# A change to a kernel

A Trainium2 kernel in Tile for eight cores. Each change is traced through the code before it is run; then its result is given, and at the end why.

## The inputs

From the reference program:

~~~python
kernel_name = 'mk_xattn_seq_d1_seqx_r4_4a12cb'
~~~

The reference program's inputs, by name, type and shape, before any split over the cores:

~~~text
x: bfloat16 [4, 512, 320]
ctx_2048: bfloat16 [4, 512, 512]
fside_Bx4x4_0: bfloat16 [4, 4, 4]
L0_xattn_w_q: bfloat16 [320, 320]
L0_xattn_w_k: bfloat16 [512, 320]
L0_xattn_w_v: bfloat16 [512, 320]
L0_xattn_w_k_ip: bfloat16 [512, 320]
L0_xattn_w_v_ip: bfloat16 [512, 320]
L0_xattn_w_out: bfloat16 [320, 320]
L0_xattn_b_out: bfloat16 [320]
~~~

## The kernel

This version passes the check below.

~~~python
from contextlib import ExitStack
import ml_dtypes
import numpy as np
import concourse.bass as bass
import concourse.tile as tile
from concourse import mybir
BF = mybir.dt.bfloat16
F32 = mybir.dt.float32
ALU = mybir.AluOpType
ACTF = mybir.ActivationFunctionType
ENG = mybir.EngineType
SHIFT = 25.0
MASKV = 200.0
COL0 = (0, 128, 192)
RGS = ((0, 1, 2, 3), (0, 1, 2, 3), (2, 3))
HEAD0 = (0, 8, 12)
PVORDER = (0, 2, 3, 1, 4)
ORDER = ((0, 0), (1, 0), (0, 1), (0, 2), (1, 1), (1, 2))
C_ID, C_MM, C_SELK, C_HM, C_I2, C_END = 0, 128, 256, 264, 266, 330
F_GX, F_GY, F_SC, F_BOUND, F_TM, F_IM, F_HM, F_END = 0, 32, 64, 68, 69, 70, 71, 73
def input_shard_spec():
    ab = ("core_a", "core_b")
    return {
        "x": (ab, "hbm", None),
        "ctx_2048": (ab, None, None),
        "fside_Bx4x4_0": (ab, None, None),
    }
def bc(ap, dims):
    return bass.AP(tensor=ap.tensor, offset=ap.offset, ap=[list(ap.ap[0])] + [list(d) for d in dims])
def table():
    a = np.zeros((128, C_END), np.float32)
    a[:, C_ID:C_ID + 128] = np.eye(128)
    a[:, C_I2:C_I2 + 64] = np.tile(np.eye(64), (2, 1))
    for g in range(4):
        a[0:4, C_MM + 32 * g] = MASKV
        for m in range(4):
            a[m, C_MM + 32 * g + 1 + m] = -MASKV
            a[32, C_MM + 32 * g + 1 + m] = MASKV
        a[32 * g, C_SELK:C_SELK + 4] = -MASKV
        for m in range(4):
            a[32 * g + 1 + m, C_SELK + 4 + m] = -MASKV
        a[32 * g:32 * g + 16, C_HM] = 1.0
        a[32 * g + 16:32 * g + 32, C_HM + 1] = 1.0
    f = np.zeros((128, F_END), np.float32)
    f[:, F_GX:F_GX + 32] = np.arange(32)
    f[:, F_GY:F_GY + 16] = np.arange(16)
    f[:, F_SC:F_SC + 4] = (31.0, 15.0, 31.0, 15.0)
    f[:, F_BOUND] = 3.0e38
    f[0::32, F_BOUND] = MASKV
    f[0:120, F_TM] = 1.0
    f[120:128, F_IM] = 1.0
    f[:, F_HM:F_HM + 2] = a[:, C_HM:C_HM + 2]
    ab = a.astype(ml_dtypes.bfloat16)
    return np.concatenate([ab, f.view(ml_dtypes.bfloat16)], axis=1)
def kernel(tc, ins, outs):
    nc = tc.nc
    x, ctx, fs = ins["x"], ins["ctx_2048"], ins["fside_Bx4x4_0"]
    w_q, w_k, w_v = ins["L0_xattn_w_q"], ins["L0_xattn_w_k"], ins["L0_xattn_w_v"]
    w_ki, w_vi, w_o, b_o = (ins["L0_xattn_w_k_ip"], ins["L0_xattn_w_v_ip"], ins["L0_xattn_w_out"], ins["L0_xattn_b_out"])
    out = outs[0]
    tab = nc.inline_tensor(table(), name="tab")
    with ExitStack() as es:
        cp = es.enter_context(tc.sbuf_pool(name="const", bufs=1))
        ptp = es.enter_context(tc.sbuf_pool(name="probs", bufs=20))
        wp = es.enter_context(tc.sbuf_pool(name="work", bufs=3))
        ps_s = es.enter_context(tc.psum_pool(name="ps_s", bufs=3))
        ps_m = es.enter_context(tc.psum_pool(name="ps_m", bufs=2))
        es.enter_context(tc.manual_schedule(engines={ENG.PE, ENG.Activation, ENG.DVE, ENG.SP}))
        ca = cp.tile([128, C_END + 2 * F_END], BF, name="ca")
        bb = cp.tile([8, 4], BF, name="bb")
        x_sb = cp.tile([128, 2, 320], BF, name="x_sb")
        wq_sb = cp.tile([128, 3, 320], BF, name="wq_sb")
        cx = [cp.tile([128, 2, 512], BF, name=f"cx{i}") for i in range(2)]
        wk_sb = cp.tile([128, 4, 320], BF, name="wk_sb")
        wki_sb = cp.tile([128, 4, 320], BF, name="wki_sb")
        wv_sb = cp.tile([128, 4, 320], BF, name="wv_sb")
        wvi_sb = cp.tile([128, 4, 320], BF, name="wvi_sb")
        wo_sb = cp.tile([128, 3, 320], BF, name="wo_sb")
        brow = cp.tile([128, 320], BF, name="brow")
        bias_sb = cp.tile([128, 320], BF, name="bias_sb")
        orow = cp.tile([128, 128], BF, name="orow")
        ld = nc.sync.dma_start
        cv = ctx[0].rearrange("(k p) n -> p k n", p=128)
        r128 = lambda w: w.rearrange("(k p) n -> p k n", p=128)
        nc.gpsimd.memset(wq_sb[0:64, 2, :], 0.0)
        nc.gpsimd.memset(wo_sb[0:64, 2, :], 0.0)
        nc.scalar.dma_start(out=ca[:], in_=tab[:, :])
        nc.scalar.dma_start(out=bb[0:4, :], in_=fs[0])
        ld(out=x_sb[:], in_=x[0].rearrange("(k p) n -> p k n", p=128))
        ld(out=cx[0][:], in_=cv[:, 0:2, :])
        ld(out=wq_sb[:, 0:2, :], in_=r128(w_q[0:256, :]))
        ld(out=wq_sb[64:128, 2, :], in_=w_q[256:320, :])
        ld(out=wk_sb[:], in_=r128(w_k))
        ld(out=cx[1][:], in_=cv[:, 2:4, :])
        ld(out=wki_sb[:], in_=r128(w_ki))
        ld(out=wv_sb[:], in_=r128(w_v))
        ld(out=wvi_sb[:], in_=r128(w_vi))
        ld(out=wo_sb[:, 0:2, :], in_=r128(w_o[0:256, :]))
        ld(out=wo_sb[64:128, 2, :], in_=w_o[256:320, :])
        nc.gpsimd.memset(brow[:], 0.0)
        ld(out=brow[0:1, :], in_=b_o.rearrange("(o n) -> o n", o=1))
        ld(out=bias_sb[:], in_=bass.AP(tensor=b_o[:].tensor, offset=0, ap=[[0, 128], [1, 320]]))
        nc.gpsimd.memset(orow[:], 0.0)
        nc.gpsimd.memset(orow[0:1, :], 1.0)
        ident = ca[:, C_ID:C_ID + 128]
        cf = ca[:, C_END:C_END + 2 * F_END].bitcast(F32)
        tmask = cf[:, F_TM:F_TM + 1]
        imask = cf[:, F_IM:F_IM + 1]
        wz = cp.tile([128, 512], BF, name="wz")
        nc.vector.memset(wz[:], 0.0)
        scr = cp.tile([128, 1], F32, name="scr")
        nc.scalar.activation(out=scr[:], in_=wz[:, 0:1], func=ACTF.Exp, bias=0.0, scale=1.0)
        pid = nc.vector.partition_id()
        half = pid % 2
        def warm(n):
            w = ps_m.tile([128, 512], F32, name="warm", tag="m")
            for _ in range(n):
                nc.tensor.matmul(w[:], wz[:, 0:128], wz[:], start=True, stop=True)
        warm(5)
        inside = cp.tile([128, 256], BF, name="inside")
        nc.gpsimd.memset(inside[:], 0.0)
        nc.gpsimd.memset(inside[32:33, :], 1.0)
        bx = cp.tile([4, 4], F32, name="bx")
        ge = cp.tile([4, 64], F32, name="ge")
        le = cp.tile([4, 64], F32, name="le")
        grid = cf[0:4, F_GX:F_GX + 64].rearrange("p (a b) -> p a b", a=2)
        def mask_chain(part):
            if part == 1:
                return mask_chain2()
            nc.vector.tensor_tensor(out=bx[:], in0=bb[0:4, :], in1=cf[0:4, F_SC:F_SC + 4], op=ALU.mult)
            for dst, lo, op in ((ge, 0, ALU.is_ge), (le, 2, ALU.is_le)):
                nc.vector.tensor_tensor(out=dst[:].rearrange("p (a b) -> p a b", a=2), in0=grid, in1=bc(bx[:, lo:lo + 2], [[1, 2], [0, 32]]), op=op)
        def mask_chain2():
            nc.vector.tensor_tensor(out=ge[:], in0=ge[:], in1=le[:], op=ALU.mult)
            gys = ge[:, bass.ds(half * 8 + 32, 8)]
            nc.vector.tensor_tensor(
                out=inside[0:4, :].rearrange("p (a b) -> p a b", a=8),
                in0=bc(gys, [[1, 8], [0, 32]]),
                in1=bc(ge[:, 0:32], [[0, 8], [1, 32]]), op=ALU.mult)
        selk = cp.tile([128, 128], BF, name="selk")
        nc.gpsimd.memset(selk[:], 0.0)
        nc.gpsimd.tensor_copy(out=selk[:, 120:128], in_=ca[:, C_SELK:C_SELK + 8])
        Va = [cp.tile([128, 21, 17] if kb < 3 else [128, 20, 34], BF, name=f"Va{kb}") for kb in range(4)]
        for kb in range(3):
            nc.gpsimd.memset(Va[kb][:, :, 16:17], 1.0)
            nc.gpsimd.memset(Va[kb][:, 20:21, 0:16], 0.0)
        nc.gpsimd.tensor_copy(out=Va[3][:, :, 16:17], in_=bc(tmask, [[0, 20], [0, 1]]))
        nc.gpsimd.tensor_copy(out=Va[3][:, :, 33:34], in_=bc(imask, [[0, 20], [0, 1]]))
        at2 = [cp.tile([128, 2, 128], BF, name=f"at2{qb}") for qb in range(2)]
        for qb in range(2):
            nc.gpsimd.memset(at2[qb][:, :, 0:64], 0.0)
        xT = cp.tile([128, 3, 256], BF, name="xT")
        pxt = [ps_s.tile([128, 2, 256], BF, name="pxt0", tag="s"), ps_m.tile([128, 1, 256], BF, name="pxt1", tag="m")]
        for k in range(3):
            for qb in range(2):
                nc.tensor.transpose(pxt[k // 2][:, k % 2, qb * 128:(qb + 1) * 128], x_sb[:, qb, COL0[k]:COL0[k] + 128], ident)
        nc.vector.tensor_copy(out=xT[:, 0:2, :], in_=pxt[0][:])
        nc.scalar.copy(out=xT[:, 2, :], in_=pxt[1][:, 0, :])
        ctxT = [cp.tile([128, 4, 256], BF, name=f"ctxT{hf}") for hf in range(2)]
        def do_ctx(hf, j, eng):
            pt = ps_s.tile([128, 4, 128], BF, name="ptc", tag="s") if hf == 0 else ps_m.tile([128, 4, 128], BF, name="ptc", tag="m")
            for ct in range(4):
                nc.tensor.transpose(pt[:, ct, :], cx[hf][:, j, ct * 128:(ct + 1) * 128], ident)
            eng(out=ctxT[hf][:, :, j * 128:(j + 1) * 128], in_=pt[:])
        qbd = [[cp.tile([128, 2, 128], BF, name=f"qbd{c}{qb}") for qb in range(2)] for c in range(3)]
        mq = [cp.tile([128, 2, 128], BF, name=f"mq{qb}") for qb in range(2)]
        def spread_dve(c, qb, src):
            nc.vector.tensor_tensor(out=qbd[c][qb][:], in0=bc(src, [[0, 2], [1, 128]]),
                                    in1=bc(ca[:, C_HM:C_HM + 2], [[1, 2], [0, 128]]), op=ALU.mult)
        def spread_act(c, qb, src):
            for j in range(2):
                nc.scalar.activation(out=qbd[c][qb][:, j, :], in_=src, func=ACTF.Copy, bias=0.0, scale=cf[:, F_HM + j:F_HM + j + 1])
        def do_q0():
            pq = ps_s.tile([128, 2, 512], F32, name="pq0", tag="s")
            for qb in range(2):
                for k in range(3):
                    nc.tensor.matmul(pq[:, qb, 0:128], wq_sb[:, k, 0:128], xT[:, k, qb * 128:(qb + 1) * 128], start=(k == 0), stop=(k == 2))
            spread_dve(0, 0, pq[:, 0, 0:128])
            return lambda: spread_act(0, 1, pq[:, 1, 0:128])
        def do_q(c, spread):
            pq = ps_m.tile([128, 256], F32, name="pq", tag="m")
            for k in range(3):
                nc.tensor.matmul(pq[:], wq_sb[:, k, COL0[c]:COL0[c] + 128], xT[:, k, :], start=(k == 0), stop=(k == 2))
            for qb in range(2):
                spread(c, qb, pq[:, qb * 128:(qb + 1) * 128])
        def do_mask():
            pm = ps_m.tile([128, 256], F32, name="pm", tag="m")
            nc.tensor.matmul(pm[:], ca[:, C_MM:C_MM + 128], inside[:], start=True, stop=True)
            def clamp(qb):
                nc.vector.tensor_scalar(out=mq[qb][:], in0=bc(pm[:, qb * 128:(qb + 1) * 128], [[0, 2], [1, 128]]),
                                        scalar1=cf[:, F_BOUND:F_BOUND + 1], scalar2=None, op0=ALU.min)
            clamp(0)
            clamp(1)
        KT = [[cp.tile([128, 256], BF, name=f"KT{c}{hf}") for hf in range(2)] for c in range(3)]
        pks = {}
        def k_part(c, hf, part, eng=None, ps=None):
            o = COL0[c]
            n = 256 if hf == 0 else 248
            ps = ps or ps_m
            if part == 0:
                pks[c, hf] = ps.tile([128, 256], F32, name="pk", tag="s" if ps is ps_s else "m")
            pk = pks[c, hf]
            for ct in (0, 1) if part == 0 else (2, 3):
                nc.tensor.matmul(pk[:, 0:n], wk_sb[:, ct, o:o + 128], ctxT[hf][:, ct, 0:n], start=(ct == 0), stop=(ct == 3))
            if part == 1:
                if hf == 1:
                    for ct in range(4):
                        nc.tensor.matmul(pk[:, 248:256], wki_sb[:, ct, o:o + 128], ctxT[1][:, ct, 248:256], start=(ct == 0), stop=(ct == 3))
                eng(out=KT[c][hf][:], in_=pk[:])
        pvs = {}
        def v_part(kb, part):
            if part == 0:
                pvs[kb] = ps_m.tile([128, 320], F32, name="pv", tag="m")
            pv = pvs[kb]
            w = wv_sb if kb < 4 else wvi_sb
            k = min(kb, 3)
            cT = ctxT[k // 2][:, :, (k % 2) * 128:(k % 2) * 128 + 128]
            for ct in (0, 1) if part == 0 else (2, 3):
                nc.tensor.matmul(pv[:], cT[:, ct, :], w[:, ct, :], start=(ct == 0), stop=(ct == 3))
            if part == 0:
                return
            src = pv[:].rearrange("p (h d) -> p h d", d=16)
            if kb < 3:
                nc.vector.tensor_copy(out=Va[kb][:, 0:20, 0:16], in_=src)
            elif kb == 3:
                nc.vector.tensor_scalar(out=Va[3][:, :, 0:16], in0=src, scalar1=tmask, scalar2=None, op0=ALU.mult)
            else:
                nc.vector.tensor_scalar(out=Va[3][:, :, 17:33], in0=src, scalar1=imask, scalar2=None, op0=ALU.mult)
        aT = [[cp.tile([128, 128], BF, name=f"aT{qb}{c}") for c in range(3)] for qb in range(2)]
        probs = {}
        def score_mms(t):
            qb, c, rgp, kp = t
            ops = []
            if rgp == "half":
                s = ps_s.tile([128, 2, 4, 128], F32, name="s", tag="s")
                q = slice(64 * kp, 64 * kp + 64)
                for kc in range(4):
                    for i, rg in enumerate((2, 3)):
                        r = slice(32 * rg, 32 * rg + 32)
                        ops.append((s[:, i, kc, :], KT[c][kc // 2][r, (kc % 2) * 128:(kc % 2) * 128 + 128], qbd[c][qb][r, :, q], True, kc != 3))
                for i, rg in enumerate((2, 3)):
                    r = slice(32 * rg, 32 * rg + 32)
                    ops.append((s[:, i, 3, :], selk[r, :], mq[qb][r, :, q], False, True))
                return s, ops
            s = ps_s.tile([128, 2, 2, 256], F32, name="s", tag="s")
            for k in range(2):
                kc = 2 * kp + k
                for i, rg in enumerate(rgp):
                    r = slice(32 * rg, 32 * rg + 32)
                    ops.append((s[:, i, k, :], KT[c][kp][r, k * 128:k * 128 + 128], qbd[c][qb][r, :, :], True, kc != 3))
            if kp == 1:
                for i, rg in enumerate(rgp):
                    r = slice(32 * rg, 32 * rg + 32)
                    ops.append((s[:, i, 1, :], selk[r, :], mq[qb][r, :, :], False, True))
            return s, ops
        def scores(ts):
            made = [score_mms(t) for t in ts]
            n = max(len(m[1]) for m in made)
            for j in range(0, n, 2):
                for _, ops in made:
                    for (o, l, r, st, sp) in ops[j:j + 2]:
                        nc.tensor.matmul(o, l, r, start=st, stop=sp, skip_group_check=True)
            for t, (s, _) in zip(ts, made):
                pt = ptp.tile([128, 1024], BF, name="pt", tag="pt")
                nc.scalar.activation(out=pt[:], in_=s[:].rearrange("p a b c -> p (a b c)"), func=ACTF.Exp, bias=-SHIFT, scale=0.25)
                probs[t] = pt
        accs = {}
        def pv(t, first, last):
            qb, c, rgp, kp = t
            if first:
                accs[qb, c] = ps_m.tile([128, 512], F32, name="acc", tag="m")
            acc = accs[qb, c][:, 0:408].rearrange("p (h s d) -> p h s d", s=3, d=17)
            n = 0
            for i, rg in enumerate(rgp):
                for j in range(2):
                    slot = 2 * (rg - RGS[c][0]) + j
                    h = HEAD0[c] + 2 * rg + j
                    for k in range(2):
                        kc = 2 * kp + k
                        o = (i * 4 + k * 2 + j) * 128
                        if kc == 3:
                            dst, v = acc[:, slot, 0:3:2, :], Va[3][:, h, :].rearrange("p (s d) -> p s d", s=2)
                        else:
                            dst, v = acc[:, slot, 0:2, :], Va[kc][:, h:h + 2, :]
                        nc.tensor.matmul(dst, probs[t][:, o:o + 128], v, start=(first and n == 0), stop=(last and n == 7), skip_group_check=True)
                        n += 1
        ats = {}
        def norm(qb, c):
            nh = 2 * len(RGS[c])
            a4 = accs[qb, c][:, 0:408].rearrange("p (h s d) -> p h s d", s=3, d=17)[:, :, 0:3:2, :]
            at = at2[qb] if c == 2 else wp.tile([128, 2, 128], BF, name="at", tag="at")
            o = 64 if c == 2 else 0
            rec = wp.tile([128, 8, 2], F32, name="rec", tag="rec")
            nc.vector.reciprocal(out=rec[:, 0:nh, :], in_=a4[:, 0:nh, :, 16])
            nc.vector.tensor_tensor(out=at[:, :, o:128].rearrange("p t (h d) -> p h t d", d=16), in0=a4[:, 0:nh, :, 0:16],
                                    in1=bc(rec[:, 0:nh, :], [[2, nh], [1, 2], [0, 16]]), op=ALU.mult)
            ats[qb, c] = at
        def trans(qb, c):
            pat = accs[qb, c][:, 0:128]
            for t in range(2):
                nc.tensor.matmul(pat, ats[qb, c][:, t, :], ident, start=(t == 0), stop=(t == 1))
            nc.vector.tensor_copy(out=aT[qb][c][:], in_=pat)
        atH = [cp.tile([128, 2, 128], BF, name=f"atH{i}") for i in range(2)]
        aTH = [cp.tile([128, 128], BF, name=f"aTH{i}") for i in range(2)]
        for i in range(2):
            nc.gpsimd.memset(atH[i][:], 0.0)
            nc.gpsimd.memset(aTH[i][:], 0.0)
        def pv_half(t):
            i = t[3]
            accs["half", i] = ps_m.tile([128, 512], F32, name="acc", tag="m")
            acc = accs["half", i][:, 0:136].rearrange("p (g j s d) -> p g j s d", g=2, j=2, s=2)
            for kc in range(4):
                for g in range(2):
                    h = 16 + 2 * g
                    dst, v = (acc[:, g], Va[3][:, h:h + 2, :].rearrange("p j (s d) -> p j s d", s=2)) if kc == 3 else (acc[:, g, :, 0, :], Va[kc][:, h:h + 2, :])
                    nc.tensor.matmul(dst, probs[t][:, (g * 4 + kc) * 128:(g * 4 + kc) * 128 + 128], v, start=(kc == 0 and g == 0), stop=(kc == 3 and g == 1), skip_group_check=True)
        def norm_half(i):
            acc = accs["half", i][:, 0:136].rearrange("p (g j s d) -> p g j s d", g=2, j=2, s=2)
            rec = wp.tile([128, 2, 2, 2], F32, name="rech", tag="rech")
            nc.vector.reciprocal(out=rec[:], in_=acc[:, :, :, :, 16])
            for j in range(2):
                r = slice(64 * j, 64 * j + 64)
                nc.vector.tensor_tensor(out=atH[i][r, :, 64:128].rearrange("p t (g j d) -> p g j t d", g=2, j=2)[:, :, j], in0=acc[r, :, j, :, 0:16],
                                        in1=bc(rec[r, :, j, :], [[4, 2], [1, 2], [0, 16]]), op=ALU.mult)
        def trans_half(i):
            pat = accs["half", i][:, 0:64]
            for t in range(2):
                nc.tensor.matmul(pat, atH[i][:, t, :], ca[:, C_I2:C_I2 + 64], start=(t == 0), stop=(t == 1))
            nc.vector.tensor_copy(out=aTH[i][:, 64 * i:64 * i + 64], in_=pat)
        pos = {}
        def resid(qb):
            pos[qb] = ps_s.tile([128, 2, 512], F32, name="po", tag="s")
            for n in range(2):
                cols = slice(160 * n, 160 * n + 160)
                nc.tensor.matmul(pos[qb][:, n, 0:160], ident, x_sb[:, qb, cols], start=True, stop=False, skip_group_check=True)
                nc.tensor.matmul(pos[qb][:, n, 0:160], orow[:], brow[:, cols], start=False, stop=False, skip_group_check=True)
        def proj1(w, c):
            for n in range(2):
                nc.tensor.matmul(pos[1][:, n, 0:160], w, wo_sb[:, c, 160 * n:160 * n + 160], start=False, stop=(c == 2), skip_group_check=True)
        def proj0():
            po = ps_m.tile([128, 320], F32, name="po0", tag="m")
            for c in range(3):
                nc.tensor.matmul(po[:], aT[0][c][:], wo_sb[:, c, :], start=(c == 0), stop=(c == 2))
            nc.vector.tensor_tensor(out=y0[:], in0=po[:], in1=xb[:], op=ALU.add)
            send(0, y0[:])
        xb = cp.tile([128, 320], F32, name="xb")
        nc.gpsimd.tensor_tensor(out=xb[:], in0=x_sb[:, 0, :], in1=bias_sb[:], op=ALU.add)
        y0 = cp.tile([128, 320], BF, name="y0")
        yh = [cp.tile([128, 320], BF, name=f"yh{i}") for i in range(2)]
        every = [cp.tile([128, 8, 320], BF, name=f"every{i}") for i in range(3)]
        part = [slice(0, 128), slice(0, 64), slice(64, 128)]
        def send(i, src):
            cc.remote_dma_broadcast_einops(every[i][part[i]], src, remote_sem=sems[i], repeat="R p f -> S p R f")
        def emit_half(i):
            r = part[1 + i]
            if i == 0:
                nc.vector.tensor_copy(out=yh[i][r, :].rearrange("p (n f) -> p n f", n=2), in_=pos[1][r, :, 0:160])
            else:
                nc.vector.tensor_copy(out=yh[i][r, 0:160], in_=pos[1][r, 0, 0:160])
                nc.scalar.copy(out=yh[i][r, 160:320], in_=pos[1][r, 1, 0:160])
            send(1 + i, yh[i][r, :])
        vcopy, acopy = nc.vector.tensor_copy, nc.scalar.copy
        do_ctx(0, 0, vcopy)
        do_ctx(0, 1, acopy)
        mask_chain(0)
        spread01 = do_q0()
        k_part(0, 0, 0, ps=ps_m)
        k_part(0, 0, 1, acopy)
        spread01()
        mask_chain(1)
        do_ctx(1, 0, vcopy)
        do_ctx(1, 1, acopy)
        pairs = []
        for (qb, c) in ORDER:
            if c < 2:
                pairs += [[(qb, c, (0, 1), 0), (qb, c, (2, 3), 0)], [(qb, c, (0, 1), 1), (qb, c, (2, 3), 1)]]
            else:
                kind = "half" if qb == 1 else (2, 3)
                pairs += [[(qb, c, kind, 0), (qb, c, kind, 1)]]
        tiles = [t for p in pairs for t in p]
        idx = {t: i for i, t in enumerate(tiles)}
        clk = {"pe": 0.0, "dve": 0.3, "act": 0.3}
        ev = {}
        slots = [0.0, 0.0]
        owner = {}
        todo = []
        def on_dve(name, dur, extra=0.1):
            clk["dve"] = max(clk["dve"], clk["pe"] + 0.2) + dur
            ev[name] = clk["dve"] + extra
        def item(name, cost, needs, fn, dve=None, alloc=False, release=False, needed=None):
            todo.append(dict(name=name, cost=cost, needs=needs, fn=fn, dve=dve, alloc=alloc, release=release))
        def add_k(c, hf):
            item(f"k{c}{hf}a", 0.27, ["ctx1"] if hf else [], lambda: k_part(c, hf, 0), alloc=f"k{c}{hf}")
            item(f"k{c}{hf}b", 0.27 + 0.1 * hf, [f"k{c}{hf}a"], lambda: k_part(c, hf, 1, vcopy), dve=(f"K{c}{hf}", 0.33), release=f"k{c}{hf}")
        def add_v(kb, t_min):
            ev[f"wv{kb}"] = t_min
            item(f"v{kb}a", 0.33, [f"wv{kb}"], lambda: v_part(kb, 0), alloc=f"v{kb}")
            item(f"v{kb}b", 0.33, [f"v{kb}a"], lambda: v_part(kb, 1), dve=(f"V{kb}", 0.4), release=f"v{kb}")
        def step_items(j):
            qb, c = ORDER[j]
            ts = [t for t in tiles if t[0] == qb and t[1] == c]
            for i, t in enumerate(ts):
                vs = ["V0", "V1"] if t[3] == 0 else ["V2", "V3", "V4"]
                last = i == len(ts) - 1
                def fn(t=t, i=i, last=last):
                    pv(t, i == 0, last)
                    if last:
                        norm(qb, c)
                item(f"pv{idx[t]}", 0.22, [f"E{idx[t]}", "v4b"] + vs + ([f"pv{idx[t] - 1}"] if i else []), fn,
                     dve=(f"N{j}", 0.65) if last else None, alloc=f"acc{j}" if i == 0 else False)
            item(f"tr{j}", 0.14, [f"N{j}"], lambda: trans(qb, c), dve=(f"T{j}", 0.25), release=f"acc{j}")
        def step_half(i):
            t = (1, 2, "half", i)
            item(f"pv{idx[t]}", 0.25, [f"E{idx[t]}"], lambda: (pv_half(t), norm_half(i)), dve=(f"NH{i}", 0.65), alloc=f"acch{i}")
            item(f"trh{i}", 0.14, [f"NH{i}"], lambda: trans_half(i), dve=(f"TH{i}", 0.25), release=f"acch{i}")
            item(f"ph{i}", 0.2, [f"TH{i}", "p11"], lambda: (proj1(aTH[i][:], 2), emit_half(i)), dve=(f"YH{i}", 0.4))
        ev["inside"] = 0.0
        ev["ctx1"] = 0.75
        item("mask", 0.14, ["inside"], do_mask, dve=("MQ", 0.75), alloc="mask", release="mask")
        add_k(0, 1)
        todo[0]["needs"] = ["inside", "S0"]
        add_k(1, 0)
        item("q1", 0.4, [], lambda: do_q(1, spread_dve), dve=("Q1", 0.7), alloc="q1", release="q1")
        add_k(1, 1)
        add_v(0, 1.5)
        add_v(1, 1.5)
        add_k(2, 0)
        item("q2", 0.4, ["k01b"], lambda: do_q(2, spread_dve), dve=("Q2", 0.7), alloc="q2", release="q2")
        add_k(2, 1)
        add_v(2, 1.5)
        add_v(3, 1.5)
        add_v(4, 2.5)
        for it in todo[3:]:
            it["needs"] = it["needs"] + ["k01b"]
        for j in PVORDER:
            step_items(j)
            if j == 3:
                item("y0", 0.5, ["T0", "T2", "T3"], proj0, dve=("Y0", 0.4), alloc="po0", release="po0")
        item("re1", 0.36, ["S9"], lambda: resid(1))
        item("p10", 0.17, ["re1", "T1"], lambda: proj1(aT[1][0][:], 0))
        step_half(0)
        item("p11", 0.17, ["p10", "T4"], lambda: proj1(aT[1][1][:], 1))
        step_half(1)
        def pair_needs(p):
            t = pairs[p][0]
            qb, c, _, kp = t
            n = [f"K{c}{kp}" if (c, kp) != (0, 0) else "go"]
            if c:
                n.append(f"Q{c}")
            if kp == 1 or c == 2:
                n += ["MQ", f"K{c}1"]
            if p:
                n.append(f"E{2 * p - 2}")
            return n
        ev["go"] = 0.0
        def ready(it):
            if any(n not in ev for n in it["needs"]):
                return None
            t = max([0.0] + [ev[n] for n in it["needs"]])
            if it["alloc"]:
                free = [f for f in slots if f is not None]
                if not free:
                    return None
                t = max(t, min(free))
            return t
        def issue(it):
            clk["pe"] = max(clk["pe"], ready(it)) + it["cost"]
            if it["alloc"]:
                k = min((i for i in range(2) if slots[i] is not None), key=lambda i: slots[i])
                owner[it["alloc"]] = k
                slots[k] = None
            it["fn"]()
            ev[it["name"]] = clk["pe"]
            if it["dve"]:
                on_dve(*it["dve"])
                if it["release"]:
                    slots[owner[it["release"]]] = clk["dve"] + 0.1
            todo.remove(it)
        def issue_pair(p):
            scores(pairs[p])
            start = max([clk["pe"]] + [ev[n] for n in pair_needs(p)])
            done = start + (0.4 if pairs[p][0][3] == 0 and pairs[p][0][1] < 2 else 0.52)
            clk["pe"] = done + 0.1
            for i in range(2):
                clk["act"] = max(clk["act"], done + 0.2) + 0.904
                ev[f"E{2 * p + i}"] = clk["act"] + 0.1
            ev[f"S{p}"] = done
        with tc.collective(replica_groups=[list(range(8))], shared_outs=[e[:] for e in every], sems=3) as cc:
            sems = cc.sems
            p = 0
            while p < len(pairs) or todo:
                rs = None
                if p < len(pairs) and all(n in ev for n in pair_needs(p)):
                    rs = max(ev[n] for n in pair_needs(p))
                cand = [(r, i) for i, r in ((i, ready(it)) for i, it in enumerate(todo)) if r is not None]
                if rs is not None and (rs <= clk["pe"] + 0.12 or not cand):
                    issue_pair(p)
                    p += 1
                    continue
                now = [i for r, i in cand if r <= clk["pe"]]
                if now:
                    issue(todo[now[0]])
                    continue
                assert cand, (p, [(t['name'], [n for n in t['needs'] if n not in ev]) for t in todo], slots)
                r, i = min(cand)
                if rs is not None and rs <= r + 0.15:
                    issue_pair(p)
                    p += 1
                else:
                    issue(todo[i])
            ov = out.rearrange("b (h k p) n -> k p (b h) n", h=2, k=2, p=128)
            for i in range(3):
                cc.wait_inc(sems[i], 16, acquire=[every[i][part[i]]])
                nc.sync.dma_start(out=ov[min(i, 1)][part[i]], in_=every[i][part[i]])
~~~

## The check

Each version is built for the chip and then run in the instruction-level simulator with its race detector on. The run must end, and the outputs must be finite and agree with the reference within bounds. A version can fail by a data race, a semaphore race, a deadlock, NaN or inf, wrong values, a read of memory that it has not written, or a refusal by the build. The simulator fills memory that was never written with NaN and refuses most reads of bytes that still belong to an earlier tile. Tile gives a tile its slot at its first write; tiles of one tag take their slots in the order in which the code first writes them, while other ready work may be reordered; a deadlock over slots is found when the kernel is built.

## Change 1, to the kernel above

~~~diff
--- before.py
+++ after.py
@@ -17,7 +17,7 @@
 PVORDER = (0, 2, 3, 1, 4)
 ORDER = ((0, 0), (1, 0), (0, 1), (0, 2), (1, 1), (1, 2))
 C_ID, C_MM, C_SELK, C_HM, C_I2, C_END = 0, 128, 256, 264, 266, 330
-F_GX, F_GY, F_SC, F_BOUND, F_TM, F_IM, F_HM, F_END = 0, 32, 64, 68, 69, 70, 71, 73
+F_GX, F_GY, F_SC, F_BOUND, F_TM, F_IM, F_IM4, F_HM, F_END = 0, 32, 64, 68, 69, 70, 71, 72, 74
 def input_shard_spec():
     ab = ("core_a", "core_b")
     return {
@@ -49,6 +49,8 @@
     f[0::32, F_BOUND] = MASKV
     f[0:120, F_TM] = 1.0
     f[120:128, F_IM] = 1.0
+    for g in range(4):
+        f[32 * g + 24:32 * g + 32, F_IM4] = 1.0
     f[:, F_HM:F_HM + 2] = a[:, C_HM:C_HM + 2]
     ab = a.astype(ml_dtypes.bfloat16)
     return np.concatenate([ab, f.view(ml_dtypes.bfloat16)], axis=1)
@@ -64,7 +66,11 @@
         ptp = es.enter_context(tc.sbuf_pool(name="probs", bufs=20))
         wp = es.enter_context(tc.sbuf_pool(name="work", bufs=3))
         ps_s = es.enter_context(tc.psum_pool(name="ps_s", bufs=3))
-        ps_m = es.enter_context(tc.psum_pool(name="ps_m", bufs=2))
+        ps_m = es.enter_context(tc.psum_pool(name="ps_m", bufs=1))
+        slot = [0]
+        def mtile(shape, dt, name):
+            slot[0] ^= 1
+            return ps_m.tile(shape, dt, name=name, tag=f"m{slot[0]}")
         es.enter_context(tc.manual_schedule(engines={ENG.PE, ENG.Activation, ENG.DVE, ENG.SP}))
         ca = cp.tile([128, C_END + 2 * F_END], BF, name="ca")
         bb = cp.tile([8, 4], BF, name="bb")
@@ -106,6 +112,7 @@
         cf = ca[:, C_END:C_END + 2 * F_END].bitcast(F32)
         tmask = cf[:, F_TM:F_TM + 1]
         imask = cf[:, F_IM:F_IM + 1]
+        imask4 = cf[:, F_IM4:F_IM4 + 1]
         wz = cp.tile([128, 512], BF, name="wz")
         nc.vector.memset(wz[:], 0.0)
         scr = cp.tile([128, 1], F32, name="scr")
@@ -113,7 +120,7 @@
         pid = nc.vector.partition_id()
         half = pid % 2
         def warm(n):
-            w = ps_m.tile([128, 512], F32, name="warm", tag="m")
+            w = mtile([128, 512], F32, "warm")
             for _ in range(n):
                 nc.tensor.matmul(w[:], wz[:, 0:128], wz[:], start=True, stop=True)
         warm(5)
@@ -144,13 +151,14 @@
         for kb in range(3):
             nc.gpsimd.memset(Va[kb][:, :, 16:17], 1.0)
             nc.gpsimd.memset(Va[kb][:, 20:21, 0:16], 0.0)
+        nc.gpsimd.memset(Va[3][:, :, 17:33], 0.0)
         nc.gpsimd.tensor_copy(out=Va[3][:, :, 16:17], in_=bc(tmask, [[0, 20], [0, 1]]))
         nc.gpsimd.tensor_copy(out=Va[3][:, :, 33:34], in_=bc(imask, [[0, 20], [0, 1]]))
         at2 = [cp.tile([128, 2, 128], BF, name=f"at2{qb}") for qb in range(2)]
         for qb in range(2):
             nc.gpsimd.memset(at2[qb][:, :, 0:64], 0.0)
         xT = cp.tile([128, 3, 256], BF, name="xT")
-        pxt = [ps_s.tile([128, 2, 256], BF, name="pxt0", tag="s"), ps_m.tile([128, 1, 256], BF, name="pxt1", tag="m")]
+        pxt = [ps_s.tile([128, 2, 256], BF, name="pxt0", tag="s"), mtile([128, 1, 256], BF, "pxt1")]
         for k in range(3):
             for qb in range(2):
                 nc.tensor.transpose(pxt[k // 2][:, k % 2, qb * 128:(qb + 1) * 128], x_sb[:, qb, COL0[k]:COL0[k] + 128], ident)
@@ -158,7 +166,7 @@
         nc.scalar.copy(out=xT[:, 2, :], in_=pxt[1][:, 0, :])
         ctxT = [cp.tile([128, 4, 256], BF, name=f"ctxT{hf}") for hf in range(2)]
         def do_ctx(hf, j, eng):
-            pt = ps_s.tile([128, 4, 128], BF, name="ptc", tag="s") if hf == 0 else ps_m.tile([128, 4, 128], BF, name="ptc", tag="m")
+            pt = ps_s.tile([128, 4, 128], BF, name="ptc", tag="s") if hf == 0 else mtile([128, 4, 128], BF, "ptc")
             for ct in range(4):
                 nc.tensor.transpose(pt[:, ct, :], cx[hf][:, j, ct * 128:(ct + 1) * 128], ident)
             eng(out=ctxT[hf][:, :, j * 128:(j + 1) * 128], in_=pt[:])
@@ -178,27 +186,31 @@
             spread_dve(0, 0, pq[:, 0, 0:128])
             return lambda: spread_act(0, 1, pq[:, 1, 0:128])
         def do_q(c, spread):
-            pq = ps_m.tile([128, 256], F32, name="pq", tag="m")
+            pq = mtile([128, 256], F32, "pq")
             for k in range(3):
-                nc.tensor.matmul(pq[:], wq_sb[:, k, COL0[c]:COL0[c] + 128], xT[:, k, :], start=(k == 0), stop=(k == 2))
+                if c < 2:
+                    nc.tensor.matmul(pq[:], wq_sb[:, k, COL0[c]:COL0[c] + 128], xT[:, k, :], start=(k == 0), stop=(k == 2))
+                    continue
+                for hf in range(2):
+                    nc.tensor.matmul(pq[64 * hf:64 * hf + 64, :], wq_sb[:, k, 256:320], xT[:, k, :], start=(k == 0), stop=(k == 2), skip_group_check=True)
             for qb in range(2):
                 spread(c, qb, pq[:, qb * 128:(qb + 1) * 128])
         def do_mask():
-            pm = ps_m.tile([128, 256], F32, name="pm", tag="m")
+            pm = mtile([128, 256], F32, "pm")
             nc.tensor.matmul(pm[:], ca[:, C_MM:C_MM + 128], inside[:], start=True, stop=True)
             def clamp(qb):
                 nc.vector.tensor_scalar(out=mq[qb][:], in0=bc(pm[:, qb * 128:(qb + 1) * 128], [[0, 2], [1, 128]]),
                                         scalar1=cf[:, F_BOUND:F_BOUND + 1], scalar2=None, op0=ALU.min)
             clamp(0)
             clamp(1)
-        KT = [[cp.tile([128, 256], BF, name=f"KT{c}{hf}") for hf in range(2)] for c in range(3)]
+        KT = [[cp.tile([128, 256], BF, name=f"KT{c}{hf}") for hf in range(2)] for c in range(2)]
+        KT2 = cp.tile([128, 256], BF, name="KT2")
         pks = {}
-        def k_part(c, hf, part, eng=None, ps=None):
+        def k_part(c, hf, part, eng=None):
             o = COL0[c]
             n = 256 if hf == 0 else 248
-            ps = ps or ps_m
             if part == 0:
-                pks[c, hf] = ps.tile([128, 256], F32, name="pk", tag="s" if ps is ps_s else "m")
+                pks[c, hf] = mtile([128, 256], F32, "pk")
             pk = pks[c, hf]
             for ct in (0, 1) if part == 0 else (2, 3):
                 nc.tensor.matmul(pk[:, 0:n], wk_sb[:, ct, o:o + 128], ctxT[hf][:, ct, 0:n], start=(ct == 0), stop=(ct == 3))
@@ -207,25 +219,39 @@
                     for ct in range(4):
                         nc.tensor.matmul(pk[:, 248:256], wki_sb[:, ct, o:o + 128], ctxT[1][:, ct, 248:256], start=(ct == 0), stop=(ct == 3))
                 eng(out=KT[c][hf][:], in_=pk[:])
+        def k2_all(eng):
+            pk = mtile([128, 256], F32, "pk")
+            for ct in range(4):
+                for hf in range(2):
+                    n = 256 - 8 * hf
+                    nc.tensor.matmul(pk[64 * hf:64 * hf + 64, 0:n], wk_sb[:, ct, 256:320], ctxT[hf][:, ct, 0:n], start=(ct == 0), stop=(ct == 3), skip_group_check=True)
+            for ct in range(4):
+                nc.tensor.matmul(pk[64:128, 248:256], wki_sb[:, ct, 256:320], ctxT[1][:, ct, 248:256], start=False, stop=(ct == 3), skip_group_check=True)
+            eng(out=KT2[:], in_=pk[:])
         pvs = {}
+        def v_ip():
+            pv = mtile([128, 80], F32, "pv")
+            for ct in range(4):
+                for g in range(4):
+                    nc.tensor.matmul(pv[32 * g:32 * g + 32, :], ctxT[1][:, ct, 224:256], wvi_sb[:, ct, 80 * g:80 * g + 80], start=(ct == 0), stop=(ct == 3), skip_group_check=True)
+            for g in range(4):
+                r = slice(32 * g, 32 * g + 32)
+                nc.vector.tensor_scalar(out=Va[3][96:128, 5 * g:5 * g + 5, 17:33], in0=pv[r, :].rearrange("p (h d) -> p h d", d=16),
+                                        scalar1=imask4[r, :], scalar2=None, op0=ALU.mult)
         def v_part(kb, part):
             if part == 0:
-                pvs[kb] = ps_m.tile([128, 320], F32, name="pv", tag="m")
+                pvs[kb] = mtile([128, 320], F32, "pv")
             pv = pvs[kb]
-            w = wv_sb if kb < 4 else wvi_sb
-            k = min(kb, 3)
-            cT = ctxT[k // 2][:, :, (k % 2) * 128:(k % 2) * 128 + 128]
+            cT = ctxT[kb // 2][:, :, (kb % 2) * 128:(kb % 2) * 128 + 128]
             for ct in (0, 1) if part == 0 else (2, 3):
-                nc.tensor.matmul(pv[:], cT[:, ct, :], w[:, ct, :], start=(ct == 0), stop=(ct == 3))
+                nc.tensor.matmul(pv[:], cT[:, ct, :], wv_sb[:, ct, :], start=(ct == 0), stop=(ct == 3))
             if part == 0:
                 return
             src = pv[:].rearrange("p (h d) -> p h d", d=16)
             if kb < 3:
                 nc.vector.tensor_copy(out=Va[kb][:, 0:20, 0:16], in_=src)
-            elif kb == 3:
+            else:
                 nc.vector.tensor_scalar(out=Va[3][:, :, 0:16], in0=src, scalar1=tmask, scalar2=None, op0=ALU.mult)
-            else:
-                nc.vector.tensor_scalar(out=Va[3][:, :, 17:33], in0=src, scalar1=imask, scalar2=None, op0=ALU.mult)
         aT = [[cp.tile([128, 128], BF, name=f"aT{qb}{c}") for c in range(3)] for qb in range(2)]
         probs = {}
         def score_mms(t):
@@ -234,20 +260,23 @@
             if rgp == "half":
                 s = ps_s.tile([128, 2, 4, 128], F32, name="s", tag="s")
                 q = slice(64 * kp, 64 * kp + 64)
-                for kc in range(4):
-                    for i, rg in enumerate((2, 3)):
-                        r = slice(32 * rg, 32 * rg + 32)
-                        ops.append((s[:, i, kc, :], KT[c][kc // 2][r, (kc % 2) * 128:(kc % 2) * 128 + 128], qbd[c][qb][r, :, q], True, kc != 3))
-                for i, rg in enumerate((2, 3)):
-                    r = slice(32 * rg, 32 * rg + 32)
-                    ops.append((s[:, i, 3, :], selk[r, :], mq[qb][r, :, q], False, True))
+                for hf in (0, 1) if kp == 0 else (1, 0):
+                    for k in range(2):
+                        for i in range(2):
+                            r = slice(64 * hf + 32 * i, 64 * hf + 32 * i + 32)
+                            ops.append((s[:, i, 2 * hf + k, :], KT2[r, k * 128:k * 128 + 128], qbd[c][qb][r, :, q], True, hf + k != 2))
+                    for i in range(2 * hf):
+                        r = slice(64 + 32 * i, 96 + 32 * i)
+                        ops.append((s[:, i, 3, :], selk[r, :], mq[qb][r, :, q], False, True))
                 return s, ops
             s = ps_s.tile([128, 2, 2, 256], F32, name="s", tag="s")
+            if c == 2:
+                rgp = (2 * kp, 2 * kp + 1)
             for k in range(2):
                 kc = 2 * kp + k
                 for i, rg in enumerate(rgp):
                     r = slice(32 * rg, 32 * rg + 32)
-                    ops.append((s[:, i, k, :], KT[c][kp][r, k * 128:k * 128 + 128], qbd[c][qb][r, :, :], True, kc != 3))
+                    ops.append((s[:, i, k, :], (KT[c][kp] if c < 2 else KT2)[r, k * 128:k * 128 + 128], qbd[c][qb][r, :, :], True, kc != 3))
             if kp == 1:
                 for i, rg in enumerate(rgp):
                     r = slice(32 * rg, 32 * rg + 32)
@@ -268,7 +297,7 @@
         def pv(t, first, last):
             qb, c, rgp, kp = t
             if first:
-                accs[qb, c] = ps_m.tile([128, 512], F32, name="acc", tag="m")
+                accs[qb, c] = mtile([128, 512], F32, "acc")
             acc = accs[qb, c][:, 0:408].rearrange("p (h s d) -> p h s d", s=3, d=17)
             n = 0
             for i, rg in enumerate(rgp):
@@ -307,7 +336,7 @@
             nc.gpsimd.memset(aTH[i][:], 0.0)
         def pv_half(t):
             i = t[3]
-            accs["half", i] = ps_m.tile([128, 512], F32, name="acc", tag="m")
+            accs["half", i] = mtile([128, 512], F32, "acc")
             acc = accs["half", i][:, 0:136].rearrange("p (g j s d) -> p g j s d", g=2, j=2, s=2)
             for kc in range(4):
                 for g in range(2):
@@ -338,7 +367,7 @@
             for n in range(2):
                 nc.tensor.matmul(pos[1][:, n, 0:160], w, wo_sb[:, c, 160 * n:160 * n + 160], start=False, stop=(c == 2), skip_group_check=True)
         def proj0():
-            po = ps_m.tile([128, 320], F32, name="po0", tag="m")
+            po = mtile([128, 320], F32, "po0")
             for c in range(3):
                 nc.tensor.matmul(po[:], aT[0][c][:], wo_sb[:, c, :], start=(c == 0), stop=(c == 2))
             nc.vector.tensor_tensor(out=y0[:], in0=po[:], in1=xb[:], op=ALU.add)
@@ -364,7 +393,7 @@
         do_ctx(0, 1, acopy)
         mask_chain(0)
         spread01 = do_q0()
-        k_part(0, 0, 0, ps=ps_m)
+        k_part(0, 0, 0)
         k_part(0, 0, 1, acopy)
         spread01()
         mask_chain(1)
@@ -424,12 +453,12 @@
         add_k(1, 1)
         add_v(0, 1.5)
         add_v(1, 1.5)
-        add_k(2, 0)
+        item("k2", 0.85, [], lambda: k2_all(vcopy), dve=("K2", 0.33), alloc="k2", release="k2")
         item("q2", 0.4, ["k01b"], lambda: do_q(2, spread_dve), dve=("Q2", 0.7), alloc="q2", release="q2")
-        add_k(2, 1)
         add_v(2, 1.5)
         add_v(3, 1.5)
-        add_v(4, 2.5)
+        ev["wvi"] = 2.5
+        item("v4b", 0.4, ["wvi"], v_ip, dve=("V4", 0.6), alloc="v4", release="v4")
         for it in todo[3:]:
             it["needs"] = it["needs"] + ["k01b"]
         for j in PVORDER:
@@ -444,11 +473,11 @@
         def pair_needs(p):
             t = pairs[p][0]
             qb, c, _, kp = t
-            n = [f"K{c}{kp}" if (c, kp) != (0, 0) else "go"]
+            n = ["K2" if c == 2 else f"K{c}{kp}" if (c, kp) != (0, 0) else "go"]
             if c:
                 n.append(f"Q{c}")
             if kp == 1 or c == 2:
-                n += ["MQ", f"K{c}1"]
+                n += ["MQ"]
             if p:
                 n.append(f"E{2 * p - 2}")
             return n
@@ -469,6 +498,7 @@
                 k = min((i for i in range(2) if slots[i] is not None), key=lambda i: slots[i])
                 owner[it["alloc"]] = k
                 slots[k] = None
+                slot[0] = k ^ 1
             it["fn"]()
             ev[it["name"]] = clk["pe"]
             if it["dve"]:
@@ -479,7 +509,7 @@
         def issue_pair(p):
             scores(pairs[p])
             start = max([clk["pe"]] + [ev[n] for n in pair_needs(p)])
-            done = start + (0.4 if pairs[p][0][3] == 0 and pairs[p][0][1] < 2 else 0.52)
+            done = start + (0.4 if pairs[p][0][3] == 0 else 0.52)
             clk["pe"] = done + 0.1
             for i in range(2):
                 clk["act"] = max(clk["act"], done + 0.2) + 0.904
~~~

### Trace

**1. Hunks, in order.**
- `F_IM4` is inserted at 71; `F_HM` becomes 72 and `F_END` 74. `ca` widens from 476 to 478 bf16.
- `table()` sets rows 32g+24..32g+31 of the new column.
- `ps_m` becomes `bufs=1` with tags `m0`/`m1`, chosen by `mtile` through `slot[0]`; every `tag="m"` site is rewritten.
- `imask4` is a new view, and `Va[3][:, :, 17:33]` gets a GpSimd memset.
- `do_q(2)` writes q features 256:320 twice, to PSUM partitions 0:64 and 64:128.
- `KT[2]` becomes `KT2`, filled by `k2_all`; `k_part` loses `ps`.
- `v_ip` replaces `v_part(4)`; it uses four column tiles and four DVE writes into `Va[3][96:128]`.
- `score_mms` changes for `"half"` and for `c == 2`.
- Schedule items `k2` and `v4b`, `pair_needs`, the `slot[0] = k ^ 1` line and one time estimate change.

**2. Table.** f has 74 columns, so `np.concatenate` gives 330 + 148 = 478, which equals `C_END + 2 * F_END`. The float view starts at byte 660, a multiple of 4. `F_HM:F_HM+2` is 72:74, the last two columns; `spread_act` reads through the same name. `imask4` comes from the same `ca` DMA. Correct.

**3. PSUM space.** `ps_s` holds three slots of 4 KiB, six banks. `m0` and `m1` hold at most `[128, 512]` F32, one bank each. The total is eight of eight, as before.

**4. Could the fixed tags deadlock?** Before the scheduler, `mtile` gives warm m1, `pxt1` m0, `pk` of (0,0) m1, then the two `ptc` m0 and m1. Each earlier tile's last reader is already coded. In `issue`, `slot[0] = k ^ 1` makes the next `mtile` return tag `m{k}`, and each allocating `fn` calls `mtile` once. `slots[k] = None` stands until the releasing item has run its `fn`. Every accessor of the old tile therefore precedes the first write of the new one in code order. First trip: k = 0, tag m0. For `k2`, alloc and release are in one item, as for `mask`. For `acc{j}` the release is `trans`, whose last access is the copy from `pat`. No cycle.

**5. Could the greedy loop stall or emit a consumer early?** `pv` items need `"v4b"`, now a single item. `v4b` waits for `ev["wvi"] = 2.5` and `k01b`. The other K, Q and V allocations stand earlier in `todo`, need at most an earlier time, and face the same slot condition. Ties go to the lower index in `now[0]` and `min(cand)`, so `v2a` and `v3a` precede `v4b`; `v3b` needs no slot. Accumulators therefore cannot starve those items. `K2` is set by the `k2` item, and `pair_needs` asks for `K2`, `Q2` and `MQ` when c = 2. For c < 2 and kp = 1, the first entry is already `K{c}1`. No needed name is missing, and `V4` is still produced.

**6. `do_q(2)`.** `wq_sb[0:64, 2, :]` is zero, and rows 64:128 hold w_q 256:320. `xT` k = 2 holds features 192:320, so the sum is right. The two groups interleave with their own `start`. Do they clear each other? The Trainium skill's PSUM page confines the clear to the bank times the written quadrants: quadrants 0–1 for hf = 0, 2–3 for hf = 1. They are independent. Both copies carry heads 16..19, and the head mask repeats every 32 rows.

**7. `k2_all`.** For ct = 0, hf = 1, the start clears the whole bank in quadrants 2–3, columns 248:256 included. Those columns are not written by the n = 248 matmuls. The later ip matmuls use `start=False`: ct = 0 finds the bits clear and overwrites, and ct = 1..3 add. Rows 0:64 have n = 256. So all 256 columns are defined before `eng(out=KT2[:], in_=pk[:])`. The accumulation closes without stale data.

**8. `v_ip`.** `ctxT[1][:, ct, 224:256]` is tokens 480..511, M = 32. Group g lands at partitions 32g with 80 columns, heads 5g..5g+4. Starts are per quadrant, so they are independent. The image tokens are the last eight rows of each group, matching `imask4`. DVE writes partitions 96..127 of `Va[3]`, so row 24..31 of the group becomes 120..127. Is the shift legal? Input and scalar share r; for g = 0, 1 and 2 the output starts in another quadrant, and the skill's Vector page models input and output start quadrants separately. There is one PSUM tensor input, and the SBUF scalar is not a second SBUF tensor. Rows 0..95 come from the new memset; rows 96..119 get a finite value times 0. That memset and the DVE writes overlap on a tile, so they are ordered. Columns 16 and 33 are not touched.

**9. Full scores, c = 2.** `rgp` becomes (0,1) for kp = 0 and (2,3) for kp = 1. Rows 64·kp + 32·i of `KT2` hold half kp, and `s[:, i, k, :]` keeps its layout. `pv` unpacks its own tuple, still (2,3), so slots 0..3 and heads 16..19 stand. Masks occur at kp = 1 on rows 64 and 96, where `selk` and `mq` have the pattern. Each bank i has one row tile.

**10. Half scores, values.** The kp = 0 tile runs kc 0, 1, 2, 3 and then the masks onto kc 3, whose bits the last start set. The kp = 1 tile runs kc 2, 3, then masks (`range(2 * hf)` = 2), then kc 0, 1; those starts clear bits but leave finished data. `hf + k != 2` is False only for kc 3. The `q` slice gives 2 × 64 = 128 columns. Eight blocks per tile are written.

**11. Half scores, banks.** Bank i now receives row tiles 32i and 64+32i. The PSUM page warns that different row tiles must not write one bank at once, and Tile gives TensorE pairs queue order only. `scores` emits pairs of ops: A rows 0/32, B rows 64/96, A 0/32, B 64/96, A 64/96, B masks 64/96, A 64/96, B 0/32, A masks 64/96, B 0/32. When A switches bank A0 from row 0 to row 64, B's matmul on row 64 stands between them. The TensorE page says matmuls start and complete in program order. A's new row-64 matmul queues behind B's on the same row tile, and that one completes after A's row-0 one. When B switches from mask row 64 to row 0, A's row-64 matmul stands between: it follows B's mask on that row tile, and B's next starts after it. The writes are thus separated, though by queueing rather than a wait. This is a residual risk, not an established overlap.

**12. Leftovers.** No `KT[2]`, `v_part(4)`, `add_k(2, …)` or `ps=` call remains. With ten pairs, `S9` still exists. Semaphores and sends are unchanged.

**13. Weighing.** No certain fault was found. The riskiest new access is the half tile's second row tile into one bank, closed by the interleave in `for (o, l, r, st, sp) in ops[j:j + 2]` with in-order matmuls. Next is the quadrant shift in `Va[3][96:128, …]`. The forecast is a pass.

Verdict before the run: it passes the check (chance of passing: 77 in 100).

### Result

The version failed with a data race.

~~~text
concourse.bass_interp.WorkerRaceCondition: Worker process crashed during simulation: 1 (exit code 1), 2 (exit code 1), 3 (exit code 1), 4 (exit code 1), 5 (exit code 1), 6 (exit code 1), 7 (exit code 1), 8 (exit code 1)
Worker 1 raised bass_rust.PsumBankConflict: PSUM bank conflict (core 0): PE WRITE(s_647) and the earlier PE WRITE(s_647) both use PSUM bank 4, partitions 0-31, and nothing orders them: the earlier instruction is PE instruction #616 and engine PE is only synchronized with PE instructions through #570. PSUM collision: two Tensor Engine matmuls from different row tiles (stationary operands at SBUF partitions 0 and 64, tiling mode 32x128) write the same PSUM bank quadrant (partitions 0-127 and 0-127) without ordering. The PE array runs different row tiles of one tiling mode concurrently; on trn2 t [cut]
Prior Instruction I-653 :  PE Matmult out=[dt.float32@s_647_set+128:[[1024, 128], [1, 128]]] in=[dt.bfloat16@qbd21_201_set:[[256, 32], [128, 2], [1, 64]], dt.bfloat16@KT2_208_set+128:[[256, 32], [1, 128]]] start_tensor_calc=True stop_tensor_calc=True tile_size=(32, 128) tile_position=(0, 0) ldweights=False  layer=timed_kernel
Current Instruction I-657 :  PE Matmult out=[dt.float32@s_647_set+256:[[1024, 128], [1, 128]]] in=[dt.bfloat16@qbd21_201_set+16384:[[256, 32], [128, 2], [1, 64]], dt.bfloat16@KT2_208_set+16384:[[256, 32], [1, 128]]] start_tensor_calc=True stop_tensor_calc=True tile_size=(32, 128) tile_position=(64, 0) ldweights=False  layer=timed_kernel
Prior Instruction Traceback:
File "kernel.py", line 527, in kernel
issue_pair(p)
File "kernel.py", line 510, in issue_pair
scores(pairs[p])
File "kernel.py", line 291, in scores
nc.tensor.matmul(o, l, r, start=st, stop=sp, skip_group_check=True)
~~~

## Trying a fix

Step 11 saw these accesses but let the interleave stand as ordering. Both matmuls write s_647, bank 4: I-653 is kc 1 at +128 from KT2 row 0, I-657 is kc 2 at +256 from row 64. The changed loop with `r = slice(64 * hf + 32 * i, ...)` gives bank i two row tiles. A matmul from another tile between them is no wait, and PE is synchronized with PE only through #570. The message's end is cut. A half tile has two banks and needs all four key blocks, so four row tiles cannot each own a bank. One repair is to supply first-half keys on rows 64:128. Copying them from `pk[0:64, :]` keeps the packed projection and the packed full scores, whose bank i already has one row tile.

~~~diff
--- before.py
+++ after.py
@@ -206,4 +206,5 @@
         KT = [[cp.tile([128, 256], BF, name=f"KT{c}{hf}") for hf in range(2)] for c in range(2)]
         KT2 = cp.tile([128, 256], BF, name="KT2")
+        KH = cp.tile([128, 256], BF, name="KH")
         pks = {}
         def k_part(c, hf, part, eng=None):
@@ -229,4 +230,5 @@
                 nc.tensor.matmul(pk[64:128, 248:256], wki_sb[:, ct, 256:320], ctxT[1][:, ct, 248:256], start=False, stop=(ct == 3), skip_group_check=True)
             eng(out=KT2[:], in_=pk[:])
+            eng(out=KH[64:128, :], in_=pk[0:64, :])
         pvs = {}
         def v_ip():
@@ -261,12 +263,11 @@
                 s = ps_s.tile([128, 2, 4, 128], F32, name="s", tag="s")
                 q = slice(64 * kp, 64 * kp + 64)
-                for hf in (0, 1) if kp == 0 else (1, 0):
-                    for k in range(2):
-                        for i in range(2):
-                            r = slice(64 * hf + 32 * i, 64 * hf + 32 * i + 32)
-                            ops.append((s[:, i, 2 * hf + k, :], KT2[r, k * 128:k * 128 + 128], qbd[c][qb][r, :, q], True, hf + k != 2))
-                    for i in range(2 * hf):
+                for kc in range(4):
+                    for i in range(2):
                         r = slice(64 + 32 * i, 96 + 32 * i)
-                        ops.append((s[:, i, 3, :], selk[r, :], mq[qb][r, :, q], False, True))
+                        ops.append((s[:, i, kc, :], (KH, KT2)[kc // 2][r, (kc % 2) * 128:(kc % 2) * 128 + 128], qbd[c][qb][r, :, q], True, kc != 3))
+                for i in range(2):
+                    r = slice(64 + 32 * i, 96 + 32 * i)
+                    ops.append((s[:, i, 3, :], selk[r, :], mq[qb][r, :, q], False, True))
                 return s, ops
             s = ps_s.tile([128, 2, 2, 256], F32, name="s", tag="s")
~~~

Each half-tile bank now takes its keys and mask from one row tile, 64 + 32i, as in the passing kernel. `KH` and `KT2` together fill the space of the two removed `KT[2]` tiles, and PSUM is unchanged. Rows 0:64 of `KH` are neither written nor read. The new risk is the copy's shift from partition 0 to 64; `v_ip` already shifts quadrants. The modelled schedule is unchanged. A later fault that this one hid remains possible. Chance of passing: 88 in 100.

The patched version passed the check.

The pass confirms that half scores with one row tile per bank clear the check; the patched version was not run on a chip. The patch cures the fault. First-half keys on rows 64:128 are one repair, not the only one that the rule allows: a real wait between the row tiles' writes would also order them. The patch gives up the use of KT2 rows 0:64 in the half scores and adds a DVE copy, while the 0.33 estimate in `item("k2", ...)`, made for one copy, was left unchanged. Full scores need no mending, and the three hunks were tested only together.

## Why change 1 failed

The deciding rule is in the Trainium skill's PSUM page and in the message: different row tiles must not write one bank quadrant at the same time, and software must order them. Tile gives two TensorE writes queue order only. In the original kernel, the half scores' rows 64 and 96 each kept a bank to themselves.

A chip is exposed too: the page measured error 1004, or wrong sums, for such writes. Whether this exact interleave collides on a chip was not tested.

The trace in hindsight. Step 11 went wrong, and step 13 rested on it. Step 11 found the two row tiles, cited the warning and listed the emission order correctly, then wrote "The writes are thus separated, though by queueing rather than a wait."

The TensorE page gives in-order starts and completions, and also runs matmuls of different row tiles concurrently, starting about 4 ns apart. In-order starts and ends therefore do not by themselves exclude overlapping writes. Queue order between two TensorE writes suffices except across row tiles of one tiling mode that write one PSUM bank quadrant. Nothing printed adds a wait between `ops[2:4]` and `ops[4:6]` of one tile. That was enough to forecast the race.

Step 11 then demoted the deciding fact to "a residual risk", and step 13's "No certain fault was found" treated it as closed by the interleave. Recounted, steps 2, 3, 9, 10 and 12 hold. Step 9's one row tile per bank is the property that the patched version restores to the half scores.

To carry over. When matmuls are regrouped so that different row tiles of one tiling mode write one PSUM bank quadrant, look for a real wait or an explicit drain between those writes, or give each row tile its own bank. In-order PE issue and completion, or another tile's matmul in between, does not count as one.
